# A change to a kernel

A Trainium2 kernel in raw Bass. Each change is traced through the code before it is run; then its result is given, and at the end why.

## The inputs

The reference program's inputs, by name, type and shape:

~~~text
x: float32 [16, 256, 512]
ctx_1024: float32 [16, 256, 512]
g_xattn: float32 [1]
g_ffn: float32 [1]
L0_xattn_Wq: float32 [512, 512]
L0_xattn_Wkv: float32 [512, 1024]
L0_ffn_gate_w: float32 [512, 8]
L0_ffn_gate_b: float32 [8]
L0_ffn_w1: float32 [8, 512, 512]
L0_ffn_b1: float32 [8, 512]
L0_ffn_w2: float32 [8, 512, 512]
L0_ffn_b2: float32 [8, 512]
L0_ffn_w3: float32 [8, 512, 512]
L0_ffn_b3: float32 [8, 512]
~~~

## The kernel

This version passes the check below. Parts that the changes do not touch are left out, as marked.

~~~python
from contextlib import ExitStack
import numpy as np
import concourse.bass as bass
from concourse import mybir
F32 = mybir.dt.float32
F32R = mybir.dt.float32r
I32 = mybir.dt.int32
U32 = mybir.dt.uint32
ALU = mybir.AluOpType
ACT = mybir.ActivationFunctionType
AX_X = mybir.AxisListType.X
P = 128
B, S, D, E = 16, 256, 512, 8
TOK = B * S
TOPK = 2
DC = D // P
RC = S // P
TILE = 256
TH = TILE // P
NT_MIN = TOK * TOPK // TILE
NT = NT_MIN + E - 1
REGION = TOK
NSLOT = E * REGION
EPS = 1e-5
SCALE = 1.0 / float(np.sqrt(D))
def need(eng, sem, value):
    if not isinstance(value, int) or value > 0:
        eng.wait_ge(sem, value)
def exists(m, count):
    return not isinstance(m, int) or 0 <= m < count
def pipeline(eng, body, first, loop_first, loop_end, end):
    for i in range(first, loop_first):
        body(i)
    with eng.Fori(loop_first, loop_end) as i:
        body(i)
    for i in range(loop_end, end):
        body(i)
BATCHES = (-2, 3, B - 3, B + 2)
AHEAD = 4
def tile_pipeline(eng, body, tiles):
    for j in range(-AHEAD, 2):
        body(j, AHEAD + 1)
    with eng.Fori(2, tiles - AHEAD) as j:
        body(j, AHEAD + 1)
    for left in range(AHEAD, 0, -1):
        body(tiles - left, left)
def has_tile(j, ahead, left):
    return ahead < left and (not isinstance(j, int) or j + ahead >= 0)
def flamingo_block(nc, x, ctx_t, g_xattn, g_ffn, wq_t, wk_t, wv, gate_w, gate_b,
                   w1, w2, w3, b1, b2, b3, out, xn2_dram, slot_tok, slot_w):
    x_v = x.rearrange("b (c p) d -> b p c d", p=P)
    out_v = out.rearrange("b (c p) d -> b p c d", p=P)
# ... lines 53 to 55 left out
    with ExitStack() as ctx:
        def sem(name):
            return ctx.enter_context(nc.semaphore(name))
        def alloc(stack, name, shape, dt):
            return stack.enter_context(nc.sbuf_tensor(name, shape, dt))
# ... lines 61 to 63 left out
        tg_attn = alloc(ctx, "tg_attn", [P, 1], F32)
        tg_ffn = alloc(ctx, "tg_ffn", [P, 1], F32)
        g_raw = alloc(ctx, "g_raw", [P, 2], F32)
        iota_i = alloc(ctx, "iota_i", [P, E], I32)
        ebase_i = alloc(ctx, "ebase_i", [P, E], I32)
        jidx_i = alloc(ctx, "jidx_i", [P, NT], I32)
        iota_e = alloc(ctx, "iota_e", [P, E], F32)
# ... lines 71 to 79 left out
        with ExitStack() as tmp:
            alloc(tmp, "x_head_room", [P, 2 * RC * D], F32)
            wq_raw = alloc(tmp, "wq_raw", [P, DC, D], F32)
            wk_raw = alloc(tmp, "wk_raw", [P, DC, D], F32)
            wv_raw = alloc(tmp, "wv_raw", [P, DC, D], F32)
            wq_hi = alloc(tmp, "wq_hi", [P, DC, D], F32R)
            wq_lo = alloc(tmp, "wq_lo", [P, DC, D], F32R)
            wk_hi = alloc(tmp, "wk_hi", [P, DC, D], F32R)
            wk_lo = alloc(tmp, "wk_lo", [P, DC, D], F32R)
        x_all = alloc(ctx, "x_all", [P, B, RC, D], F32)
        with ExitStack() as ph:
# ... lines 91 to 94 left out
            c_raw = alloc(ph, "c_raw", [P, DC, S], F32)
            c_hi = alloc(ph, "c_hi", [P, DC, S], F32R)
            c_lo = alloc(ph, "c_lo", [P, DC, S], F32R)
            xn = alloc(ph, "xn", [P, RC, D], F32)
            xt_hi = alloc(ph, "xt_hi", [P, DC, S], F32R)
            xt_lo = alloc(ph, "xt_lo", [P, DC, S], F32R)
            qa_hi = alloc(ph, "qa_hi", [P, DC, S], F32R)
# ... lines 102 to 180 left out
        bank = [ctx.enter_context(nc.psum_tensor(f"bank{n}", [P, 512], F32)) for n in range(8)]
        bS = bank[0]
        bQ = [bank[1], bank[2]]
        bV = [bank[3], bank[4]]
        bG = [bank[5], bank[6]]
# ... lines 186 to 189 left out
        R_LOGIT = bR[0:E, 0:S]
        R_IND = bR[0:2 * E, 0:S]
        R_PROB = bR[:, 256:256 + RC * E]
        R_RANK = bR[:, 288:288 + RC * E]
        R_TOT = bR[:, 304:304 + RC * E]
# ... lines 195 to 201 left out
        s_wq_in = [sem(f"s_wq_in{n}") for n in range(DC)]
        s_wk_in = [sem(f"s_wk_in{n}") for n in range(DC)]
        s_wv_in = sem("s_wv_in")
        s_wq_hi, s_wk_hi, s_wv_hi, s_gw_hi = sem("s_wq_hi"), sem("s_wk_hi"), sem("s_wv_hi"), sem("s_gw_hi")
        s_wq_lo, s_wk_lo, s_wv_lo, s_gw_lo = sem("s_wq_lo"), sem("s_wk_lo"), sem("s_wv_lo"), sem("s_gw_lo")
        a_mm, a_his, a_los = sem("a_mm"), sem("a_his"), sem("a_los")
        x_in, c_in = sem("x_in"), sem("c_in")
        ln1_stat, ln1_small, xn_ready = sem("ln1_stat"), sem("ln1_small"), sem("xn_ready")
        ln2_stat, ln2_small, xn2_ready = sem("ln2_stat"), sem("ln2_small"), sem("xn2_ready")
        c_his, c_los = sem("c_his"), sem("c_los")
        tx_done, xt_his, xt_los = sem("tx_done"), sem("xt_his"), sem("xt_los")
        qa_done, qa_his, qa_los = sem("qa_done"), sem("qa_his"), sem("qa_los")
        sc_done, nbias_ready, exp_done = sem("sc_done"), sem("nbias_ready"), sem("exp_done")
        tp_done, pt_his, pt_los = sem("tp_done"), sem("pt_his"), sem("pt_los")
        v_done, v_his, v_los = sem("v_done"), sem("v_his"), sem("v_los")
        pv_done, coef_ready, x2_done, xn2_out = sem("pv_done"), sem("coef_ready"), sem("x2_done"), sem("xn2_out")
        tg_done, gt_his, gt_los = sem("tg_done"), sem("gt_his"), sem("gt_los")
# ... lines 219 to 237 left out
        NTOP, NSTEP, NTAB = 9, 9, 15
        waited = {name: sem(f"waited_{name}") for name in ("sp", "act", "pool", "dve", "pe")}
        def wait_alone(eng, name):
            eng.sem_inc(waited[name], 1)
        def tiles_in_use(eng):
            eng.wait_ge(table_step, NTAB)
            return eng.value_load(extra[0:1, 0:1], min_val=0, max_val=NT - NT_MIN) + NT_MIN
        block = ctx.enter_context(nc.Block())
        @block.sync
        def _(sp):
# ... lines 248 to 250 left out
            sp.dma_start(x_all[:, 0], x_v[0]).then_inc(x_in, 16)
            sp.dma_start(g_raw[:, 0:1], g_xattn.rearrange("(a n) -> a n", a=1).broadcast_to([P, 1])).then_inc(s_small, 16)
            sp.dma_start(g_raw[:, 1:2], g_ffn.rearrange("(a n) -> a n", a=1).broadcast_to([P, 1])).then_inc(s_small, 16)
            sp.dma_start(gw_raw[:], gate_w).then_inc(s_small, 16)
            sp.dma_start(gb[:], gate_b.rearrange("(e n) -> e n", n=1)).then_inc(s_small, 16)
            sp.dma_start(wv_raw[:], wv).then_inc(s_wv_in, 16)
            sp.wait_ge(s_zero, 1)
            sp.dma_start(slot_tok.rearrange("(p n) a -> p (n a)", p=P), zeros[:].bitcast(U32)).then_inc(s_zero_dma, 16)
            sp.dma_start(slot_w.rearrange("(p n) a -> p (n a)", p=P), zeros[:]).then_inc(s_zero_dma, 16)
            def batch(b):
                if exists(b + 1, B):
                    need(sp, c_los, b + 1)
                    sp.dma_start(c_raw[:], ctx_t[b + 1] if isinstance(b, int) else
                                 ctx_t[bass.ds(b + 1, 1)].rearrange("a p c s -> (a p) c s")).then_inc(c_in, 16)
                if exists(b + 3, B):
                    need(sp, x_in, (b + 3) * 16)
                    if isinstance(b, int) and b + 3 == 2:
                        sp.wait_ge(a_mm, DC)
                        sp.wait_ge(s_wv_lo, 1)
                    sp.dma_start(x_all[:, bass.ds(b + 3, 1)], x_v[bass.ds(b + 3, 1)].rearrange("a p c d -> p a c d")
                                 ).then_inc(x_in, 16)
                if exists(b - 1, B):
                    need(sp, xn2_ready, RC * b)
                    sp.dma_start(xn2_v[bass.ds(b - 1, 1)].rearrange("a p c d -> p a c d"),
                                 xn2[:].rearrange("p (a c) d -> p a c d", a=1)).then_inc(xn2_out, 16)
            pipeline(sp, batch, *BATCHES)
            tiles = tiles_in_use(sp)
            def load_w(n, m):
                need(sp, w_los[n], m)
                wait_alone(sp, "sp")
                e = sp.value_load(table[0:1, bass.ds(m, 1), 0:1], min_val=0, max_val=E - 1)
                sp.dma_start(w_raw[n][:], w_dram[n][bass.ds(e, 1)].rearrange("a p c d -> (a p) c d")
                             ).then_inc(w_in[n], 16)
            def load_b(n, m):
                wait_alone(sp, "sp")
                e = sp.value_load(table[0:1, bass.ds(m, 1), 0:1], min_val=0, max_val=E - 1)
                sp.dma_start(bias[n][:], b_dram[n][bass.ds(e, 1)].rearrange("a p c -> (a p) c")
                             ).then_inc(b_in[n], 16)
# ... lines 289 to 294 left out
            def tile(j, left):
                if has_tile(j, 1, left):
                    if not isinstance(j, int) or j + 1 > 0:
                        load_w(2, j + 1)
                    need(sp, relu_done[1], DC * (j + 1))
                    load_b(1, j + 1)
                if has_tile(j, 2, left):
                    if not isinstance(j, int) or j + 2 > 0:
                        load_w(1, j + 2)
                    need(sp, relu_done[0], DC * (j + 2))
                    load_b(0, j + 2)
                if has_tile(j, 3, left):
                    if not isinstance(j, int) or j + 3 > 0:
                        load_w(0, j + 3)
                if has_tile(j, 1, left):
                    need(sp, part_done, j + 1)
                    load_b(2, j + 1)
                    wait_alone(sp, "sp")
                    r = sp.value_load(table[0:1, bass.ds(j + 1, 1), 1:2], min_val=0, max_val=NSLOT - TILE)
                    sp.dma_start(wb[:], slot_w[bass.ds(r, TILE)].rearrange("n a -> a n").broadcast_to([P, TILE])
                                 ).then_inc(wb_in, 16)
                if has_tile(j, 4, left) and (not isinstance(j, int) or j + 4 > 0):
                    load_idx(j + 4)
# ... lines 318 to 331 left out
        def _(pool):
# ... lines 333 to 345 left out
            pool.iota(jidx_i[:], pattern=[[1, NT]], base=0, channel_multiplier=0).then_inc(s_iota, 1)
            pool.iota(tokall[:], pattern=[[P, B * RC]], base=0, channel_multiplier=1).then_inc(s_iota, 1)
            pool.wait_ge(s_pool_const, 5)
            def small_ln(mv, rn, done, m):
                wait_alone(pool, "pool")
                pool.tensor_scalar(rn[:, 0, :], mv[:, :, 1], EPS, None, ALU.add).then_inc(done, 1)
                pool.tensor_scalar(rn[:, 2, :], mv[:, :, 0], -1.0, None, ALU.mult).then_inc(done, 1)
                pool.wait_ge(done, 4 * m + 2)
                pool.tensor_tensor(rn[:, 1, :], rn[:, 0, :], mhalf[:], ALU.pow).then_inc(done, 1)
                pool.wait_ge(done, 4 * m + 3)
                pool.tensor_tensor(rn[:, 3, :], rn[:, 2, :], rn[:, 1, :], ALU.mult).then_inc(done, 1)
            def batch(b):
                if exists(b + 2, B):
                    need(pool, ln1_stat, RC * (b + 3))
                    need(pool, xn_ready, RC * (b + 2))
                    small_ln(mv1, rn1, ln1_small, b + 2)
                if exists(b - 2, B):
                    need(pool, slot_step, NSTEP * (b - 1))
                    if isinstance(b, int) and b == 2:
                        pool.wait_ge(s_zero_dma, 32)
                    wait_alone(pool, "pool")
                    for n in range(RC * TOPK):
                        pool.indirect_dma_start(slot_tok, bass.IndirectOffsetOnAxis(ap=slot_u[:, n:n + 1], axis=0),
                                                tok_u[:, n // TOPK:n // TOPK + 1], None).then_inc(tok_sent, 16)
                    for n in range(RC * TOPK):
                        pool.indirect_dma_start(slot_w, bass.IndirectOffsetOnAxis(ap=slot_u[:, n:n + 1], axis=0),
                                                w_out[:, n:n + 1], None).then_inc(w_sent, 16)
                if exists(b + 1, B):
                    need(pool, c_his, b + 2)
                    pool.tensor_tensor(c_lo[:], c_raw[:], c_hi[:].bitcast(F32), ALU.subtract).then_inc(c_los, 1)
                if exists(b, B):
                    need(pool, ln2_stat, RC * (b + 1))
                    need(pool, xn2_ready, RC * b)
                    small_ln(mv2, rn2, ln2_small, b)
            pipeline(pool, batch, *BATCHES)
            pool.wait_ge(xn2_out, 16 * B)
            def tile(j, left):
                if has_tile(j, 0, left):
                    for k in range(2):
                        pool.wait_ge(h_his[1], 2 * j + k + 1)
                        pool.tensor_tensor(h_lo[1][:, 2 * k:2 * k + 2], h[1][:, 2 * k:2 * k + 2],
                                           h_hi[1][:, 2 * k:2 * k + 2].bitcast(F32), ALU.subtract).then_inc(h_los[1], 1)
                if has_tile(j, 1, left):
                    for k in range(2):
                        pool.wait_ge(h_his[0], 2 * (j + 1) + k + 1)
                        pool.tensor_tensor(h_lo[0][:, 2 * k:2 * k + 2], h[0][:, 2 * k:2 * k + 2],
                                           h_hi[0][:, 2 * k:2 * k + 2].bitcast(F32), ALU.subtract).then_inc(h_los[0], 1)
                if has_tile(j, 3, left):
                    need(pool, idx_in, 16 * (j + 4))
                    need(pool, te_done, 2 * (j + 3))
                    wait_alone(pool, "pool")
                    for t in range(TH):
                        pool.indirect_dma_start(xg[:, t], None, xn2_dram,
                                                bass.IndirectOffsetOnAxis(ap=idx[:, t:t + 1], axis=0)
                                                ).then_inc(gathered, 16)
# ... lines 401 to 406 left out
        def _(act):
            def batch(b):
                if exists(b, B):
                    need(act, nbias_ready, 2 * (b + 1))
                    need(act, tp_done, b)
                    for c in range(RC):
                        act.activation(pexp[:, c], bS[:, c * S:(c + 1) * S], ACT.Exp, bias=nbias[:, c:c + 1],
                                       scale=SCALE, accum_out=ssum[:, c:c + 1]).then_inc(exp_done, 1)
                if exists(b + 1, B):
                    for k in range(2):
                        need(act, tx_done, 2 * (b + 1) + k + 1)
                        need(act, qa_done, 2 * (b + 1))
                        act.activation(xt_hi[:, 2 * k:2 * k + 2], bQ[k][:].rearrange("p (c s) -> p c s", c=2),
                                       ACT.Copy).then_inc(xt_his, 1)
                if exists(b + 2, B):
                    need(act, ln1_small, 4 * (b + 3))
                    need(act, tx_done, 2 * (b + 2))
                    for c in range(RC):
                        act.activation(xn[:, c], x_all[:, bass.ds(b + 2, 1), c].rearrange("p a d -> p (a d)"),
                                       ACT.Identity, bias=rn1[:, 3, c:c + 1], scale=rn1[:, 1, c:c + 1]
                                       ).then_inc(xn_ready, 1)
                if exists(b, B):
                    need(act, pv_done, 2 * b)
                    for k in range(RC):
                        need(act, v_done, 2 * b + k + 1)
                        act.activation(v_hi[:, k], bV[k][:], ACT.Copy).then_inc(v_his, 1)
                    need(act, tp_done, b + 1)
                    act.activation(pt_hi[:], bS[:].rearrange("p (c s) -> p c s", c=RC), ACT.Copy).then_inc(pt_his, 1)
                if exists(b - 1, B):
                    need(act, gate_done, b - 1)
                    for k in range(2):
                        need(act, tg_done, 2 * (b - 1) + k + 1)
                        act.activation(gt_hi[:, 2 * k:2 * k + 2], bG[k][:].rearrange("p (c s) -> p c s", c=2),
                                       ACT.Copy).then_inc(gt_his, 1)
                if exists(b + 1, B):
                    need(act, c_in, 16 * (b + 2))
                    need(act, v_done, 2 * (b + 1))
                    act.activation(c_hi[:], c_raw[:], ACT.Copy).then_inc(c_his, 1)
                    need(act, sc_done, b + 1)
                    for k in range(2):
                        need(act, qa_done, 2 * (b + 1) + k + 1)
                        act.activation(qa_hi[:, 2 * k:2 * k + 2], bQ[k][:].rearrange("p (c s) -> p c s", c=2),
                                       ACT.Copy).then_inc(qa_his, 1)
                if exists(b - 1, B):
                    need(act, gmax_ready, 2 * b)
                    act.activation(gexp[:], logit[:], ACT.Exp, bias=gmax[:, 1:2], accum_out=gsum[:, 0:1]
                                   ).then_inc(gexp_done, 1)
                if exists(b, B):
                    need(act, ln2_small, 4 * (b + 1))
                    need(act, tg_done, 2 * b)
                    need(act, xn2_out, 16 * b)
                    for c in range(RC):
                        act.activation(xn2[:, c], x_all[:, bass.ds(b, 1), c].rearrange("p a d -> p (a d)"),
                                       ACT.Identity, bias=rn2[:, 3, c:c + 1], scale=rn2[:, 1, c:c + 1]
                                       ).then_inc(xn2_ready, 1)
            for n in range(DC):
                act.wait_ge(s_wq_in[n], 16)
                act.activation(wq_hi[:, n], wq_raw[:, n], ACT.Copy).then_inc(s_wq_hi, 1)
            batch(-2)
            act.wait_ge(s_wv_in, 16)
            act.activation(wv_hi[:], wv_raw[:], ACT.Copy).then_inc(s_wv_hi, 1)
            for n in range(DC):
                act.wait_ge(a_mm, n + 1)
                act.activation(a_hi[:, n], bA[n][:], ACT.Copy).then_inc(a_his, 1)
            act.wait_ge(s_small, 64)
            act.activation(tg_attn[:], g_raw[:, 0:1], ACT.Tanh).then_inc(s_tanh, 1)
            act.activation(tg_ffn[:], g_raw[:, 1:2], ACT.Tanh).then_inc(s_tanh, 1)
            act.activation(gw_hi[:], gw_raw[:], ACT.Copy).then_inc(s_gw_hi, 1)
            pipeline(act, batch, -1, *BATCHES[1:])
            def split_w(n, m):
                act.wait_ge(w_in[n], 16 * (m + 1))
                need(act, l_done[n], 2 * m)
                act.activation(w_hi[n][:], w_raw[n][:], ACT.Copy).then_inc(w_his[n], 1)
            def relu(n, m):
                act.wait_ge(b_in[n], 16 * (m + 1))
# ... lines 482 to 487 left out
            def tile(j, left):
                if has_tile(j, 0, left):
                    split_w(2, j)
                    relu(1, j)
                if has_tile(j, 1, left):
                    split_w(1, j + 1)
                    relu(0, j + 1)
                if has_tile(j, 2, left):
                    split_w(0, j + 2)
                    need(act, l_done[0], 2 * (j + 2))
                    for k in range(2):
                        act.wait_ge(te_done, 2 * (j + 2) + k + 1)
                        act.activation(et_hi[:, 2 * k:2 * k + 2], bT[k][:].rearrange("p (c s) -> p c s", c=2),
                                       ACT.Copy).then_inc(et_his, 1)
# ... lines 502 to 507 left out
        def _(dve):
# ... lines 509 to 514 left out
            def stats(src_batch, st, mv, done, step_sem_base):
                wait_alone(dve, "dve")
                for c in range(RC):
                    dve.bn_stats(st[:, c], x_all[:, bass.ds(src_batch, 1), c].rearrange("p a d -> p (a d)")
                                 ).then_inc(bn_step, 1)
                dve.wait_ge(bn_step, step_sem_base + RC)
                wait_alone(dve, "dve")
                for c in range(RC):
                    dve.bn_aggr(mv[:, c], st[:, c]).then_inc(done, 1)
            def low(dst, src, hi, done):
                dve.tensor_tensor(dst, src, hi.bitcast(F32), ALU.subtract).then_inc(done, 1)
            def two(bk):
                return bk[:].rearrange("p (c s) -> p c s", c=2)
            def batch(b):
                if exists(b, B):
                    need(dve, sc_done, b + 1)
                    dve.tensor_reduce(smax[:], bS[:].rearrange("p (c s) -> p c s", c=RC), AX_X, ALU.max
                                      ).then_inc(nbias_ready, 1)
                    dve.wait_ge(nbias_ready, 2 * b + 1)
                    dve.tensor_scalar(nbias[:], smax[:], -SCALE, None, ALU.mult).then_inc(nbias_ready, 1)
                if exists(b + 2, B):
                    need(dve, x_in, 16 * (b + 3))
                    need(dve, ln1_small, 4 * (b + 2))
                    stats(b + 2, st1, mv1, ln1_stat, bn_before(b + 2, True))
                if exists(b + 1, B):
                    for k in range(2):
                        need(dve, xt_his, 2 * (b + 1) + k + 1)
                        low(xt_lo[:, 2 * k:2 * k + 2], two(bQ[k]), xt_hi[:, 2 * k:2 * k + 2], xt_los)
                if exists(b - 2, B):
                    m = b - 2
                    need(dve, rank_done, m + 1)
                    dve.tensor_copy(ind16[:, bass.ds(m * S, S)], R_IND).then_inc(slot_step, 1)
                    dve.tensor_tensor(base[:, 1], base[:, 0], R_TOT[:, 0:E], ALU.add).then_inc(slot_step, 1)
                    dve.wait_ge(slot_step, NSTEP * m + 2)
                    dve.tensor_tensor(full[:].rearrange("p c e -> p (c e)"), R_RANK,
# ... lines 550 to 559 left out
                    dve.tensor_copy(slot_u[:], pos[:].rearrange("p c k -> p (c k)")).then_inc(slot_step, 1)
                    dve.tensor_copy(tok_u[:], tokall[:, bass.ds(m * RC, RC)]).then_inc(slot_step, 1)
                    dve.tensor_copy(w_out[:].rearrange("p (c k) -> p c k", c=RC), top[:, :, 0:TOPK]
                                    ).then_inc(slot_step, 1)
                if exists(b, B):
                    for k in range(RC):
                        need(dve, v_his, 2 * b + k + 1)
                        low(v_lo[:, k], bV[k][:], v_hi[:, k], v_los)
                    need(dve, pt_his, b + 1)
                    low(pt_lo[:], two(bS), pt_hi[:], pt_los)
                if exists(b - 1, B):
                    for k in range(2):
                        need(dve, gt_his, 2 * (b - 1) + k + 1)
                        low(gt_lo[:, 2 * k:2 * k + 2], two(bG[k]), gt_hi[:, 2 * k:2 * k + 2], gt_los)
                if exists(b + 1, B):
                    for k in range(2):
                        need(dve, qa_his, 2 * (b + 1) + k + 1)
# ... lines 577 to 603 left out
                if exists(b - 1, B):
# ... lines 605 to 623 left out
                    for r in range(2):
                        dve.tensor_tensor(ind2[:, :, r], oh[:, :, 0], oh[:, :, 1], ALU.add).then_inc(top_step, 1)
            def bn_before(m, first_norm):
                if first_norm:
                    seconds = m - 2 if not isinstance(m, int) else max(0, m - 2)
                    return RC * (m + seconds)
                firsts = m + 3 if not isinstance(m, int) else min(B, m + 3)
                return RC * (m + firsts)
            for n in range(DC):
                dve.wait_ge(s_wk_in[n], 16)
                dve.tensor_copy(wk_hi[:, n], wk_raw[:, n]).then_inc(s_wk_hi, 1)
                dve.wait_ge(s_wq_hi, n + 1)
                low(wq_lo[:, n], wq_raw[:, n], wq_hi[:, n], s_wq_lo)
                dve.wait_ge(s_wk_hi, n + 1)
                low(wk_lo[:, n], wk_raw[:, n], wk_hi[:, n], s_wk_lo)
            batch(-2)
            dve.wait_ge(s_wv_hi, 1)
            low(wv_lo[:], wv_raw[:], wv_hi[:], s_wv_lo)
            for n in range(DC):
                dve.wait_ge(a_his, n + 1)
                low(a_lo[:, n], bA[n][:], a_hi[:, n], a_los)
            dve.wait_ge(s_gw_hi, 1)
            low(gw_lo[:], gw_raw[:], gw_hi[:], s_gw_lo)
            dve.wait_ge(s_tanh, 2)
            pipeline(dve, batch, -1, *BATCHES[1:])
            step = [0]
            def link(ins):
                step[0] += 1
                ins.then_inc(table_step, 1)
                dve.wait_ge(table_step, step[0])
# ... lines 654 to 675 left out
            def split_w(n, m):
                dve.wait_ge(w_his[n], m + 1)
                low(w_lo[n][:], w_raw[n][:], w_hi[n][:], w_los[n])
            def h_high(n, m):
                need(dve, l_done[n + 1], 2 * m)
                for k in range(2):
                    dve.wait_ge(relu_done[n], DC * m + 2 * k + 2)
                    dve.tensor_copy(h_hi[n][:, 2 * k:2 * k + 2], h[n][:, 2 * k:2 * k + 2]).then_inc(h_his[n], 1)
            def tile(j, left):
                if has_tile(j, 0, left):
                    split_w(2, j)
                    h_high(1, j)
                if has_tile(j, 1, left):
                    split_w(1, j + 1)
                    h_high(0, j + 1)
                if has_tile(j, 2, left):
                    split_w(0, j + 2)
                    for k in range(2):
                        dve.wait_ge(et_his, 2 * (j + 2) + k + 1)
                        low(et_lo[:, 2 * k:2 * k + 2], two(bT[k]), et_hi[:, 2 * k:2 * k + 2], et_los)
                if has_tile(j, 0, left):
                    dve.wait_ge(b_in[2], 16 * (j + 1))
                    dve.wait_ge(wb_in, 16 * (j + 1))
                    dve.tensor_scalar(nb3[:], bias[2][:], -1.0, None, ALU.mult).then_inc(wsum_step, 1)
                    dve.tensor_reduce(wsum[:], wb[:], AX_X, ALU.add).then_inc(wsum_step, 1)
                    dve.wait_ge(wsum_step, 2 * j + 2)
                    for oc in range(DC):
                        if oc % 2 == 0:
                            dve.wait_ge(l_done[2], 2 * j + oc // 2 + 1)
                        z = bL[2][oc // 2][:, (oc % 2) * TILE:(oc % 2 + 1) * TILE]
                        dve.scalar_tensor_tensor(out=junk[:].rearrange("p (h t) -> p h t", h=TH),
                                                 in0=z.rearrange("p (h t) -> p h t", h=TH), scalar=nb3[:, oc:oc + 1],
                                                 in1=wb[:].rearrange("p (t h) -> p h t", h=TH),
                                                 op0=ALU.max, op1=ALU.mult,
                                                 accum_out=acc[:, oc:oc + 1]).then_inc(tail_small, 1)
                        dve.wait_ge(tail_small, DC * j + oc + 1)
                    dve.scalar_tensor_tensor(out=vparts[:, bass.ds(j, 1)].rearrange("p a c -> p (a c)"),
                                             in0=bias[2][:], scalar=wsum[:, 0:1], in1=acc[:],
                                             op0=ALU.mult, op1=ALU.add).then_inc(part_done, 1)
# ... lines 715 to 717 left out
            def vlink(ins):
                vstep[0] += 1
                ins.then_inc(v_step, 1)
                dve.wait_ge(v_step, vstep[0])
# ... lines 722 to 741 left out
        def _(pe):
            def split_product(out_ap, left, right, done=None):
                n = len(left[0])
                for i in range(n):
                    lh, ll, rh, rl = left[0][i], left[1][i], right[0][i], right[1][i]
                    pe.matmul(out_ap, lh, rh, start=(i == 0), stop=False)
                    pe.matmul(out_ap, lh, rl, start=False, stop=False)
                    last = pe.matmul(out_ap, ll, rh, start=False, stop=(i == n - 1))
                if done is not None:
                    last.then_inc(done, 1)
            def cols(hi, lo, a, width):
                return ([hi[:, c, a:a + width] for c in range(hi.shape[1])],
                        [lo[:, c, a:a + width] for c in range(lo.shape[1])])
            def transpose_rows(src, banks, done):
                for dc in range(DC):
                    for c in range(RC):
                        last = pe.transpose(banks[dc // 2][:, (dc % 2) * S + c * P:(dc % 2) * S + (c + 1) * P],
                                            src[:, c, dc * P:(dc + 1) * P], ident[:])
                    if dc % 2 == 1:
                        last.then_inc(done, 1)
# ... lines 762 to 775 left out
            def batch(b):
                if exists(b, B):
                    need(pe, qa_los, 2 * (b + 1))
                    need(pe, c_los, b + 1)
                    need(pe, pt_los, b)
                    for c in range(RC):
                        split_product(bS[:, c * S:(c + 1) * S], cols(qa_hi, qa_lo, c * P, P), cols(c_hi, c_lo, 0, S),
                                      sc_done if c == RC - 1 else None)
                if exists(b + 1, B):
                    need(pe, xn_ready, RC * (b + 2))
                    need(pe, qa_los, 2 * (b + 1))
                    transpose_rows(xn, bQ, tx_done)
                if exists(b - 2, B):
                    need(pe, top_step, NTOP * (b - 1))
                    ind = ind2[:, :, 0]
                    pe.matmul(R_RANK, tri[:], ind, start=True, stop=True)
                    pe.matmul(R_TOT, ones[:], ind, start=True, stop=True)
                    for c in range(RC):
                        last = pe.transpose(bR[0:2 * E, c * P:(c + 1) * P],
                                            ind2[:, c].rearrange("p r e -> p (r e)"), ident[:])
                    last.then_inc(rank_done, 1)
                if exists(b, B):
                    need(pe, x2_done, 2 * b)
                    for c in range(RC):
                        split_product(bV[c][:], cols(c_hi, c_lo, c * P, P), cols(wv_hi, wv_lo, 0, D), v_done)
                    need(pe, exp_done, RC * (b + 1))
                    for k in range(RC):
                        for c in range(RC):
                            last = pe.transpose(bS[:, k * S + c * P:k * S + (c + 1) * P],
                                                pexp[:, c, k * P:(k + 1) * P], ident[:])
                    last.then_inc(tp_done, 1)
                if exists(b - 1, B):
                    need(pe, xn2_ready, RC * b)
                    need(pe, gt_los, 2 * (b - 1))
                    transpose_rows(xn2, bG, tg_done)
                if exists(b + 1, B):
                    need(pe, xt_los, 2 * (b + 2))
                    for n in range(DC):
                        split_product(bQ[n // 2][:, (n % 2) * S:(n % 2 + 1) * S], cols(a_hi, a_lo, n * P, P),
                                      cols(xt_hi, xt_lo, 0, S), qa_done if n % 2 == 1 else None)
                if exists(b - 1, B):
                    need(pe, gt_los, 2 * b)
                    need(pe, slot_step, NSTEP * (b - 2) + 4)
                    split_product(R_LOGIT, cols(gw_hi, gw_lo, 0, E), cols(gt_hi, gt_lo, 0, S), gate_done)
                if exists(b, B):
                    need(pe, pt_los, b + 1)
                    need(pe, v_los, 2 * (b + 1))
                    for c in range(RC):
                        split_product(bV[c][:], cols(pt_hi, pt_lo, c * P, P), cols(v_hi, v_lo, 0, D), pv_done)
                if exists(b - 1, B):
                    need(pe, probs_ready, b)
                    wait_alone(pe, "pe")
                    for c in range(RC):
                        last = pe.transpose(R_PROB[:, c * E:(c + 1) * E], probs[:, c * P:(c + 1) * P],
                                            ident[0:E, 0:E])
                    last.then_inc(pt8_done, 1)
            pipeline(pe, batch, *BATCHES)
            def layer(n, m, src_hi, src_lo):
                for oc in range(DC):
                    split_product(bL[n][oc // 2][:, (oc % 2) * TILE:(oc % 2 + 1) * TILE],
                                  cols(w_hi[n], w_lo[n], oc * P, P), cols(src_hi, src_lo, 0, TILE),
                                  l_done[n] if oc % 2 == 1 else None)
            def tile(j, left):
                if has_tile(j, 0, left):
                    need(pe, w_los[1], j + 1)
                    need(pe, h_los[0], 2 * (j + 1))
                    need(pe, relu_done[1], DC * j)
                    layer(1, j, h_hi[0], h_lo[0])
                if has_tile(j, 1, left):
                    need(pe, w_los[0], j + 2)
                    need(pe, et_los, 2 * (j + 2))
                    need(pe, relu_done[0], DC * (j + 1))
                    layer(0, j + 1, et_hi, et_lo)
                if has_tile(j, 2, left):
                    need(pe, gathered, 16 * TH * (j + 3))
                    need(pe, et_los, 2 * (j + 2))
                    transpose_rows(xg, bT, te_done)
                if has_tile(j, 0, left):
                    need(pe, w_los[2], j + 1)
                    need(pe, h_los[1], 2 * (j + 1))
                    need(pe, part_done, j)
                    layer(2, j, h_hi[1], h_lo[1])
# ... lines 858 to 871 left out
def _chunks(a):
    lead = a.shape[:-2]
    a = a.reshape(*lead, a.shape[-2] // P, P, a.shape[-1])
    return np.ascontiguousarray(np.swapaxes(a, -3, -2))
def kernel(x, ctx_1024, g_xattn, g_ffn, L0_xattn_Wq, L0_xattn_Wkv, L0_ffn_gate_w, L0_ffn_gate_b,
# ... lines 877 to 879 left out
    wkv = np.asarray(L0_xattn_Wkv)
    arrays = {
        "x": np.ascontiguousarray(x),
        "ctx_t": _chunks(np.swapaxes(np.asarray(ctx_1024), 1, 2)),
        "g_xattn": np.ascontiguousarray(g_xattn),
        "g_ffn": np.ascontiguousarray(g_ffn),
        "wq_t": _chunks(np.asarray(L0_xattn_Wq).T),
# ... lines 887 to 898 left out
    args = [nc.dram_tensor(f"in_{k}", a.shape, F32, kind="ExternalInput").ap() for k, a in arrays.items()]
    out = nc.dram_tensor("out", (B, S, D), F32, kind="ExternalOutput").ap()
    xn2_dram = nc.dram_tensor("xn2_dram", (TOK, D), F32).ap()
    slot_tok = nc.dram_tensor("slot_tok", (NSLOT, 1), U32).ap()
    slot_w = nc.dram_tensor("slot_w", (NSLOT, 1), F32).ap()
# ... lines 904 to 907 left out
~~~

## The check

Each version is built for the chip and then run in the instruction-level simulator with its race detector on. The run must end, and the outputs must be finite and agree with the reference within bounds. A version can fail by a data race, a semaphore race, a deadlock, NaN or inf, wrong values, a read of memory that it has not written, or a refusal by the build. The simulator fills memory that was never written with NaN and refuses most reads of bytes that still belong to an earlier tile.

## Change 1, to the kernel above

~~~diff
--- before.py
+++ after.py
@@ -35,7 +35,7 @@
         body(i)
     for i in range(loop_end, end):
         body(i)
-BATCHES = (-2, 3, B - 3, B + 2)
+BATCHES = (-1, 3, B - 3, B + 2)
 AHEAD = 4
 def tile_pipeline(eng, body, tiles):
     for j in range(-AHEAD, 2):
@@ -46,7 +46,7 @@
         body(tiles - left, left)
 def has_tile(j, ahead, left):
     return ahead < left and (not isinstance(j, int) or j + ahead >= 0)
-def flamingo_block(nc, x, ctx_t, g_xattn, g_ffn, wq_t, wk_t, wv, gate_w, gate_b,
+def flamingo_block(nc, x, x_t, ctx_t, g_xattn, g_ffn, wq_t, wk_t, wv, gate_w, gate_b,
                    w1, w2, w3, b1, b2, b3, out, xn2_dram, slot_tok, slot_w):
     x_v = x.rearrange("b (c p) d -> b p c d", p=P)
     out_v = out.rearrange("b (c p) d -> b p c d", p=P)
@@ -81,6 +81,8 @@
             alloc(tmp, "x_head_room", [P, 2 * RC * D], F32)
             wq_raw = alloc(tmp, "wq_raw", [P, DC, D], F32)
             wk_raw = alloc(tmp, "wk_raw", [P, DC, D], F32)
+            wq_mean = alloc(tmp, "wq_mean", [P, DC, 2], F32)
+            wq_c = alloc(tmp, "wq_c", [P, DC, D], F32)
             wv_raw = alloc(tmp, "wv_raw", [P, DC, D], F32)
             wq_hi = alloc(tmp, "wq_hi", [P, DC, D], F32R)
             wq_lo = alloc(tmp, "wq_lo", [P, DC, D], F32R)
@@ -95,7 +97,7 @@
             c_raw = alloc(ph, "c_raw", [P, DC, S], F32)
             c_hi = alloc(ph, "c_hi", [P, DC, S], F32R)
             c_lo = alloc(ph, "c_lo", [P, DC, S], F32R)
-            xn = alloc(ph, "xn", [P, RC, D], F32)
+            xt_raw = alloc(ph, "xt_raw", [P, DC, S], F32)
             xt_hi = alloc(ph, "xt_hi", [P, DC, S], F32R)
             xt_lo = alloc(ph, "xt_lo", [P, DC, S], F32R)
             qa_hi = alloc(ph, "qa_hi", [P, DC, S], F32R)
@@ -206,10 +208,11 @@
         s_wq_lo, s_wk_lo, s_wv_lo, s_gw_lo = sem("s_wq_lo"), sem("s_wk_lo"), sem("s_wv_lo"), sem("s_gw_lo")
         a_mm, a_his, a_los = sem("a_mm"), sem("a_his"), sem("a_los")
         x_in, c_in = sem("x_in"), sem("c_in")
-        ln1_stat, ln1_small, xn_ready = sem("ln1_stat"), sem("ln1_small"), sem("xn_ready")
+        ln1_stat, ln1_small, xt_in = sem("ln1_stat"), sem("ln1_small"), sem("xt_in")
+        s_wq_sum, s_wq_mean, s_wq_c = sem("s_wq_sum"), sem("s_wq_mean"), sem("s_wq_c")
         ln2_stat, ln2_small, xn2_ready = sem("ln2_stat"), sem("ln2_small"), sem("xn2_ready")
         c_his, c_los = sem("c_his"), sem("c_los")
-        tx_done, xt_his, xt_los = sem("tx_done"), sem("xt_his"), sem("xt_los")
+        xt_his, xt_los = sem("xt_his"), sem("xt_los")
         qa_done, qa_his, qa_los = sem("qa_done"), sem("qa_his"), sem("qa_los")
         sc_done, nbias_ready, exp_done = sem("sc_done"), sem("nbias_ready"), sem("exp_done")
         tp_done, pt_his, pt_los = sem("tp_done"), sem("pt_his"), sem("pt_los")
@@ -257,6 +260,7 @@
             sp.wait_ge(s_zero, 1)
             sp.dma_start(slot_tok.rearrange("(p n) a -> p (n a)", p=P), zeros[:].bitcast(U32)).then_inc(s_zero_dma, 16)
             sp.dma_start(slot_w.rearrange("(p n) a -> p (n a)", p=P), zeros[:]).then_inc(s_zero_dma, 16)
+            sp.dma_start(xt_raw[:], x_t[0]).then_inc(xt_in, 16)
             def batch(b):
                 if exists(b + 1, B):
                     need(sp, c_los, b + 1)
@@ -273,6 +277,11 @@
                     need(sp, xn2_ready, RC * b)
                     sp.dma_start(xn2_v[bass.ds(b - 1, 1)].rearrange("a p c d -> p a c d"),
                                  xn2[:].rearrange("p (a c) d -> p a c d", a=1)).then_inc(xn2_out, 16)
+                if exists(b + 2, B) and not (isinstance(b, int) and b + 2 == 0):
+                    need(sp, xt_los, b + 2)
+                    sp.dma_start(xt_raw[:], x_t[b + 2] if isinstance(b, int) else
+                                 x_t[bass.ds(b + 2, 1)].rearrange("a p c s -> (a p) c s")).then_inc(xt_in, 16)
+            batch(-2)
             pipeline(sp, batch, *BATCHES)
             tiles = tiles_in_use(sp)
             def load_w(n, m):
@@ -346,19 +355,23 @@
             pool.iota(jidx_i[:], pattern=[[1, NT]], base=0, channel_multiplier=0).then_inc(s_iota, 1)
             pool.iota(tokall[:], pattern=[[P, B * RC]], base=0, channel_multiplier=1).then_inc(s_iota, 1)
             pool.wait_ge(s_pool_const, 5)
-            def small_ln(mv, rn, done, m):
+            def inverse_deviation(mv, rn, done, m):
                 wait_alone(pool, "pool")
                 pool.tensor_scalar(rn[:, 0, :], mv[:, :, 1], EPS, None, ALU.add).then_inc(done, 1)
-                pool.tensor_scalar(rn[:, 2, :], mv[:, :, 0], -1.0, None, ALU.mult).then_inc(done, 1)
+                pool.wait_ge(done, 4 * m + 1)
+                pool.tensor_tensor(rn[:, 1, :], rn[:, 0, :], mhalf[:], ALU.pow).then_inc(done, 1)
                 pool.wait_ge(done, 4 * m + 2)
-                pool.tensor_tensor(rn[:, 1, :], rn[:, 0, :], mhalf[:], ALU.pow).then_inc(done, 1)
-                pool.wait_ge(done, 4 * m + 3)
-                pool.tensor_tensor(rn[:, 3, :], rn[:, 2, :], rn[:, 1, :], ALU.mult).then_inc(done, 1)
+                wait_alone(pool, "pool")
             def batch(b):
-                if exists(b + 2, B):
-                    need(pool, ln1_stat, RC * (b + 3))
-                    need(pool, xn_ready, RC * (b + 2))
-                    small_ln(mv1, rn1, ln1_small, b + 2)
+                if exists(b + 1, B):
+                    need(pool, ln1_stat, RC * (b + 2))
+                    need(pool, exp_done, RC * (b + 1))
+                    inverse_deviation(mv1, rn1, ln1_small, b + 1)
+                    pool.tensor_scalar(rn1[:, 2, :], rn1[:, 1, :], SCALE, None, ALU.mult).then_inc(ln1_small, 1)
+                    pool.tensor_scalar(rn1[:, 3, :], rn1[:, 1, :], -SCALE, None, ALU.mult).then_inc(ln1_small, 1)
+                if exists(b + 1, B):
+                    need(pool, c_his, b + 2)
+                    pool.tensor_tensor(c_lo[:], c_raw[:], c_hi[:].bitcast(F32), ALU.subtract).then_inc(c_los, 1)
                 if exists(b - 2, B):
                     need(pool, slot_step, NSTEP * (b - 1))
                     if isinstance(b, int) and b == 2:
@@ -370,13 +383,13 @@
                     for n in range(RC * TOPK):
                         pool.indirect_dma_start(slot_w, bass.IndirectOffsetOnAxis(ap=slot_u[:, n:n + 1], axis=0),
                                                 w_out[:, n:n + 1], None).then_inc(w_sent, 16)
-                if exists(b + 1, B):
-                    need(pool, c_his, b + 2)
-                    pool.tensor_tensor(c_lo[:], c_raw[:], c_hi[:].bitcast(F32), ALU.subtract).then_inc(c_los, 1)
                 if exists(b, B):
                     need(pool, ln2_stat, RC * (b + 1))
                     need(pool, xn2_ready, RC * b)
-                    small_ln(mv2, rn2, ln2_small, b)
+                    inverse_deviation(mv2, rn2, ln2_small, b)
+                    pool.tensor_scalar(rn2[:, 2, :], mv2[:, :, 0], -1.0, None, ALU.mult).then_inc(ln2_small, 1)
+                    pool.wait_ge(ln2_small, 4 * b + 3)
+                    pool.tensor_tensor(rn2[:, 3, :], rn2[:, 2, :], rn2[:, 1, :], ALU.mult).then_inc(ln2_small, 1)
             pipeline(pool, batch, *BATCHES)
             pool.wait_ge(xn2_out, 16 * B)
             def tile(j, left):
@@ -411,25 +424,21 @@
                     need(act, tp_done, b)
                     for c in range(RC):
                         act.activation(pexp[:, c], bS[:, c * S:(c + 1) * S], ACT.Exp, bias=nbias[:, c:c + 1],
-                                       scale=SCALE, accum_out=ssum[:, c:c + 1]).then_inc(exp_done, 1)
+                                       scale=rn1[:, 2, c:c + 1], accum_out=ssum[:, c:c + 1]).then_inc(exp_done, 1)
                 if exists(b + 1, B):
-                    for k in range(2):
-                        need(act, tx_done, 2 * (b + 1) + k + 1)
-                        need(act, qa_done, 2 * (b + 1))
-                        act.activation(xt_hi[:, 2 * k:2 * k + 2], bQ[k][:].rearrange("p (c s) -> p c s", c=2),
-                                       ACT.Copy).then_inc(xt_his, 1)
-                if exists(b + 2, B):
-                    need(act, ln1_small, 4 * (b + 3))
-                    need(act, tx_done, 2 * (b + 2))
-                    for c in range(RC):
-                        act.activation(xn[:, c], x_all[:, bass.ds(b + 2, 1), c].rearrange("p a d -> p (a d)"),
-                                       ACT.Identity, bias=rn1[:, 3, c:c + 1], scale=rn1[:, 1, c:c + 1]
-                                       ).then_inc(xn_ready, 1)
+                    act.wait_ge(xt_in, 16 * (b + 2))
+                    need(act, qa_done, 2 * (b + 1))
+                    act.activation(xt_hi[:], xt_raw[:], ACT.Copy).then_inc(xt_his, 1)
                 if exists(b, B):
                     need(act, pv_done, 2 * b)
                     for k in range(RC):
                         need(act, v_done, 2 * b + k + 1)
                         act.activation(v_hi[:, k], bV[k][:], ACT.Copy).then_inc(v_his, 1)
+                if exists(b + 1, B):
+                    need(act, c_in, 16 * (b + 2))
+                    need(act, v_done, 2 * (b + 1))
+                    act.activation(c_hi[:], c_raw[:], ACT.Copy).then_inc(c_his, 1)
+                if exists(b, B):
                     need(act, tp_done, b + 1)
                     act.activation(pt_hi[:], bS[:].rearrange("p (c s) -> p c s", c=RC), ACT.Copy).then_inc(pt_his, 1)
                 if exists(b - 1, B):
@@ -439,9 +448,6 @@
                         act.activation(gt_hi[:, 2 * k:2 * k + 2], bG[k][:].rearrange("p (c s) -> p c s", c=2),
                                        ACT.Copy).then_inc(gt_his, 1)
                 if exists(b + 1, B):
-                    need(act, c_in, 16 * (b + 2))
-                    need(act, v_done, 2 * (b + 1))
-                    act.activation(c_hi[:], c_raw[:], ACT.Copy).then_inc(c_his, 1)
                     need(act, sc_done, b + 1)
                     for k in range(2):
                         need(act, qa_done, 2 * (b + 1) + k + 1)
@@ -460,9 +466,10 @@
                                        ACT.Identity, bias=rn2[:, 3, c:c + 1], scale=rn2[:, 1, c:c + 1]
                                        ).then_inc(xn2_ready, 1)
             for n in range(DC):
-                act.wait_ge(s_wq_in[n], 16)
-                act.activation(wq_hi[:, n], wq_raw[:, n], ACT.Copy).then_inc(s_wq_hi, 1)
-            batch(-2)
+                act.wait_ge(s_wq_mean, n + 1)
+                act.activation(wq_c[:, n], wq_raw[:, n], ACT.Identity, bias=wq_mean[:, n, 1:2]).then_inc(s_wq_c, 1)
+                act.wait_ge(s_wq_c, n + 1)
+                act.activation(wq_hi[:, n], wq_c[:, n], ACT.Copy).then_inc(s_wq_hi, 1)
             act.wait_ge(s_wv_in, 16)
             act.activation(wv_hi[:], wv_raw[:], ACT.Copy).then_inc(s_wv_hi, 1)
             for n in range(DC):
@@ -472,7 +479,7 @@
             act.activation(tg_attn[:], g_raw[:, 0:1], ACT.Tanh).then_inc(s_tanh, 1)
             act.activation(tg_ffn[:], g_raw[:, 1:2], ACT.Tanh).then_inc(s_tanh, 1)
             act.activation(gw_hi[:], gw_raw[:], ACT.Copy).then_inc(s_gw_hi, 1)
-            pipeline(act, batch, -1, *BATCHES[1:])
+            pipeline(act, batch, *BATCHES)
             def split_w(n, m):
                 act.wait_ge(w_in[n], 16 * (m + 1))
                 need(act, l_done[n], 2 * m)
@@ -531,15 +538,24 @@
                     dve.tensor_reduce(smax[:], bS[:].rearrange("p (c s) -> p c s", c=RC), AX_X, ALU.max
                                       ).then_inc(nbias_ready, 1)
                     dve.wait_ge(nbias_ready, 2 * b + 1)
-                    dve.tensor_scalar(nbias[:], smax[:], -SCALE, None, ALU.mult).then_inc(nbias_ready, 1)
-                if exists(b + 2, B):
-                    need(dve, x_in, 16 * (b + 3))
-                    need(dve, ln1_small, 4 * (b + 2))
-                    stats(b + 2, st1, mv1, ln1_stat, bn_before(b + 2, True))
+                    need(dve, ln1_small, 4 * (b + 1))
+                    dve.tensor_tensor(nbias[:], smax[:], rn1[:, 3, :], ALU.mult).then_inc(nbias_ready, 1)
                 if exists(b + 1, B):
+                    need(dve, x_in, 16 * (b + 2))
+                    need(dve, ln1_small, 4 * (b + 1))
+                    stats(b + 1, st1, mv1, ln1_stat, bn_before(b + 1, True))
+                    need(dve, xt_his, b + 2)
+                    low(xt_lo[:], xt_raw[:], xt_hi[:], xt_los)
+                if exists(b, B):
+                    for k in range(RC):
+                        need(dve, v_his, 2 * b + k + 1)
+                        low(v_lo[:, k], bV[k][:], v_hi[:, k], v_los)
+                    need(dve, pt_his, b + 1)
+                    low(pt_lo[:], two(bS), pt_hi[:], pt_los)
+                if exists(b - 1, B):
                     for k in range(2):
-                        need(dve, xt_his, 2 * (b + 1) + k + 1)
-                        low(xt_lo[:, 2 * k:2 * k + 2], two(bQ[k]), xt_hi[:, 2 * k:2 * k + 2], xt_los)
+                        need(dve, gt_his, 2 * (b - 1) + k + 1)
+                        low(gt_lo[:, 2 * k:2 * k + 2], two(bG[k]), gt_hi[:, 2 * k:2 * k + 2], gt_los)
                 if exists(b - 2, B):
                     m = b - 2
                     need(dve, rank_done, m + 1)
@@ -561,16 +577,6 @@
                     dve.tensor_copy(tok_u[:], tokall[:, bass.ds(m * RC, RC)]).then_inc(slot_step, 1)
                     dve.tensor_copy(w_out[:].rearrange("p (c k) -> p c k", c=RC), top[:, :, 0:TOPK]
                                     ).then_inc(slot_step, 1)
-                if exists(b, B):
-                    for k in range(RC):
-                        need(dve, v_his, 2 * b + k + 1)
-                        low(v_lo[:, k], bV[k][:], v_hi[:, k], v_los)
-                    need(dve, pt_his, b + 1)
-                    low(pt_lo[:], two(bS), pt_hi[:], pt_los)
-                if exists(b - 1, B):
-                    for k in range(2):
-                        need(dve, gt_his, 2 * (b - 1) + k + 1)
-                        low(gt_lo[:, 2 * k:2 * k + 2], two(bG[k]), gt_hi[:, 2 * k:2 * k + 2], gt_los)
                 if exists(b + 1, B):
                     for k in range(2):
                         need(dve, qa_his, 2 * (b + 1) + k + 1)
@@ -625,18 +631,25 @@
                         dve.tensor_tensor(ind2[:, :, r], oh[:, :, 0], oh[:, :, 1], ALU.add).then_inc(top_step, 1)
             def bn_before(m, first_norm):
                 if first_norm:
-                    seconds = m - 2 if not isinstance(m, int) else max(0, m - 2)
+                    seconds = m - 1 if not isinstance(m, int) else max(0, m - 1)
                     return RC * (m + seconds)
-                firsts = m + 3 if not isinstance(m, int) else min(B, m + 3)
+                firsts = m + 2 if not isinstance(m, int) else min(B, m + 2)
                 return RC * (m + firsts)
+            def wq_minus_mean(n):
+                dve.wait_ge(s_wq_in[n], 16)
+                dve.tensor_reduce(wq_mean[:, n, 0:1], wq_raw[:, n], AX_X, ALU.add).then_inc(s_wq_sum, 1)
+                dve.wait_ge(s_wq_sum, n + 1)
+                dve.tensor_scalar(wq_mean[:, n, 1:2], wq_mean[:, n, 0:1], -1.0 / D, None, ALU.mult).then_inc(s_wq_mean, 1)
+            wq_minus_mean(0)
             for n in range(DC):
+                if n + 1 < DC:
+                    wq_minus_mean(n + 1)
                 dve.wait_ge(s_wk_in[n], 16)
                 dve.tensor_copy(wk_hi[:, n], wk_raw[:, n]).then_inc(s_wk_hi, 1)
                 dve.wait_ge(s_wq_hi, n + 1)
-                low(wq_lo[:, n], wq_raw[:, n], wq_hi[:, n], s_wq_lo)
+                low(wq_lo[:, n], wq_c[:, n], wq_hi[:, n], s_wq_lo)
                 dve.wait_ge(s_wk_hi, n + 1)
                 low(wk_lo[:, n], wk_raw[:, n], wk_hi[:, n], s_wk_lo)
-            batch(-2)
             dve.wait_ge(s_wv_hi, 1)
             low(wv_lo[:], wv_raw[:], wv_hi[:], s_wv_lo)
             for n in range(DC):
@@ -645,7 +658,7 @@
             dve.wait_ge(s_gw_hi, 1)
             low(gw_lo[:], gw_raw[:], gw_hi[:], s_gw_lo)
             dve.wait_ge(s_tanh, 2)
-            pipeline(dve, batch, -1, *BATCHES[1:])
+            pipeline(dve, batch, *BATCHES)
             step = [0]
             def link(ins):
                 step[0] += 1
@@ -781,10 +794,10 @@
                     for c in range(RC):
                         split_product(bS[:, c * S:(c + 1) * S], cols(qa_hi, qa_lo, c * P, P), cols(c_hi, c_lo, 0, S),
                                       sc_done if c == RC - 1 else None)
-                if exists(b + 1, B):
-                    need(pe, xn_ready, RC * (b + 2))
-                    need(pe, qa_los, 2 * (b + 1))
-                    transpose_rows(xn, bQ, tx_done)
+                if exists(b, B):
+                    need(pe, x2_done, 2 * b)
+                    for c in range(RC):
+                        split_product(bV[c][:], cols(c_hi, c_lo, c * P, P), cols(wv_hi, wv_lo, 0, D), v_done)
                 if exists(b - 2, B):
                     need(pe, top_step, NTOP * (b - 1))
                     ind = ind2[:, :, 0]
@@ -795,9 +808,6 @@
                                             ind2[:, c].rearrange("p r e -> p (r e)"), ident[:])
                     last.then_inc(rank_done, 1)
                 if exists(b, B):
-                    need(pe, x2_done, 2 * b)
-                    for c in range(RC):
-                        split_product(bV[c][:], cols(c_hi, c_lo, c * P, P), cols(wv_hi, wv_lo, 0, D), v_done)
                     need(pe, exp_done, RC * (b + 1))
                     for k in range(RC):
                         for c in range(RC):
@@ -809,7 +819,8 @@
                     need(pe, gt_los, 2 * (b - 1))
                     transpose_rows(xn2, bG, tg_done)
                 if exists(b + 1, B):
-                    need(pe, xt_los, 2 * (b + 2))
+                    need(pe, xt_los, b + 2)
+                    need(pe, qa_los, 2 * (b + 1))
                     for n in range(DC):
                         split_product(bQ[n // 2][:, (n % 2) * S:(n % 2 + 1) * S], cols(a_hi, a_lo, n * P, P),
                                       cols(xt_hi, xt_lo, 0, S), qa_done if n % 2 == 1 else None)
@@ -880,6 +891,7 @@
     wkv = np.asarray(L0_xattn_Wkv)
     arrays = {
         "x": np.ascontiguousarray(x),
+        "x_t": _chunks(np.swapaxes(np.asarray(x), 1, 2)),
         "ctx_t": _chunks(np.swapaxes(np.asarray(ctx_1024), 1, 2)),
         "g_xattn": np.ascontiguousarray(g_xattn),
         "g_ffn": np.ascontiguousarray(g_ffn),
~~~

### Trace

1. Hunks in diff order.
- `BATCHES` starts at -1. The signature gains `x_t`.
- `tmp` gains `wq_mean` [P, DC, 2] and `wq_c` [P, DC, D].
- `ph`: `xn` becomes `xt_raw`, same bytes per partition.
- Semaphores: `xt_in`, `s_wq_sum`, `s_wq_mean`, `s_wq_c` are new; `xn_ready` and `tx_done` go.
- SP: a first `xt_raw` load, one load per batch, and an explicit `batch(-2)`.
- Pool: `inverse_deviation` replaces `small_ln`; `rn1` rows 2 and 3 become ±SCALE times the inverse deviation; the `c_lo` subtract moves up.
- ACT: Exp scale is `rn1[:, 2]`; `xt_hi` comes from `xt_raw`; `c_hi` moves up; `wq_c` is made before `wq_hi`.
- DVE: `nbias` uses `rn1[:, 3]`; statistics run one batch ahead; `xt_lo` is one instruction; blocks move; `bn_before` offsets change; `wq_minus_mean` is added.
- PE: x transposes go; the V product moves up; the Q product waits on `xt_los` at `b + 2` and on `qa_los`.
- Host: array `x_t`.

2. Batch bounds. ACT and DVE formerly called `batch(-2)` and then the pipeline from -1; now they start at -1. At b = -1 the `b + 1` arms handle item 0. SP still needs b = -2 for x item 1 and calls it explicitly. At b = -2 the `xt_raw` arm is skipped by `b + 2 == 0`, item 0 having been loaded already. No item is lost.

3. `xt_raw` chain. SP loads item 0 (`xt_in` = 16). ACT at b = -1 waits 16 and writes `xt_hi`; DVE waits `xt_his` 1 and writes `xt_lo`, raising `xt_los` to 1. SP at b = -1 waits `xt_los` 1, then loads item 1 (32). At b = 5: ACT waits 112, DVE waits 7, and SP waits 7 before loading item 7. Last load: b = 13, item 15. DVE's wait on `xt_his` puts the ACT read before the reload, and SP's wait on `xt_los` covers the DVE read. Only one load is in flight, so the mixed-completion hazard that the Trainium skill (DMA: Bandwidth & Descriptors) describes for a shared semaphore does not arise.

4. `xt_hi` reuse: ACT waits `qa_done` 2(b+1), the full product of item b. DVE's `xt_lo` follows `xt_his` b+2, which ACT raised after that wait. Covered.

5. Pool counts. Item m: row 0 gives 4m+1, which is waited; pow gives 4m+2, which is waited; two more give 4m+4. Rows 2 and 3 of `rn1` read row 1 after that wait. For `rn2`, row 2 gives 4m+3, which is waited, and then the product gives 4m+4. Four per item both ways, as the readers expect.

6. `rn1` lifetime: DVE reads row 3 after `ln1_small` 4(b+1); ACT reads row 2 after `nbias_ready`, which follows. Pool overwrites for item b+1 only after `exp_done` RC(b+1), which follows both reads. `mv1` is rewritten after `ln1_small` 4(b+1). Ordered.

7. Could the new order deadlock? At steady b, DVE `nbias` needs the Pool result of batch b-1, which needs the DVE statistics of b-1. DVE `xt_lo` needs ACT after Exp of b, which needs `nbias` of the same batch, issued earlier. SP's `xt_in` for that item came in its batch b-1. PE's Q product needs `xt_los` b+2 and the previous `qa_los`, from DVE batch b-1. At b = -1 SP issues c item 0 before the `a_mm` gate. No cycle appears.

8. V moved above the transposes of `pexp`: `c_lo` is covered by the `c_los` wait of the score product, and `bV` by `x2_done` 2b. ACT rewrites `c_hi` after `v_done` 2(b+1), later on PE than the score product; the Trainium skill (TensorE) states that matmuls complete in program order. Closed.

9. `bn_step` bases. Item m of the first norm follows m firsts and m-1 seconds; for item 0 the count is 0, for item 5 it is 2·(5+4) = 18. Second norm of item m at batch m: firsts through m+1, so m+2. Consistent with the one-batch lead.

10. `wq_c` chain: sum, wait n+1, mean, ACT waits `s_wq_mean` n+1, writes `wq_c`, waits `s_wq_c` n+1, writes `wq_hi`. DVE reads `wq_c` after `s_wq_hi`. At n = 0 DVE has already issued the mean for 1. Every byte is written first. The axis is right too: `wq_t` has the input dimension in the free axis.

11. Do the two new `tmp` tensors still fit where `tmp` was laid? `tmp` closes before `x_all` is allocated, so both start at the same place; the name `x_head_room` and the gate at `b + 3 == 2` confirm the sharing. `x_all` is 16·2·512·4 = 65536 bytes per partition. Old `tmp`: head room 8192 plus seven tensors of 8192 = 65536, an exact fit. New `tmp`: 65536 + 32 + 8192 = 73760. It now runs 8224 bytes past the end of `x_all`.

12. Offsets: `wq_raw` 8192, `wk_raw` 16384, `wq_mean` 24576, `wq_c` 24608, `wv_raw` 32800, `wq_hi` 40992, `wq_lo` 49184, `wk_hi` 57376 to 65568, `wk_lo` 65568 to 73760. `ph` opens after `x_all`, at 65536. So the tail of `wk_hi` and all of `wk_lo` lie under the first `ph` tensors. Lines 91 to 94 are left out, so which names come first is not shown. Tensors of the weight phase that must outlive `tmp`, and whose allocation is not printed, include `wv_hi`, `wv_lo`, `a_hi`, `a_lo`, each DC·D·4 = 8192 bytes.

13. Does some wait order those writers after the last use of `wk_lo`?
- `wv_hi`: ACT waits only `s_wv_in` 16 after its own `wq_hi` loop. DVE writes `wk_lo[:, 3]` after `s_wq_hi` 4 and `s_wk_hi` 4, unordered with that ACT write, and PE reads `wk_lo` later.
- `wv_lo`: DVE waits `s_wv_hi` 1, not `a_mm`, while PE reads `wk_lo`.
- `a_hi[:, 0]`: ACT waits `a_mm` 1. Products for banks 1 to 3 still read `wk_hi[:, 3]`, whose last 32 bytes are at 65536 to 65568.
- `a_lo`: follows `a_his` n+1 only, with the same exposure.

The gate `sp.wait_ge(a_mm, DC)` protects only x loads into `x_all`, which no longer spans all of `tmp`.

14. Forecast. The semaphore chains close. The overrun is fixed by byte counts, and each likely first `ph` tensor has a writer that nothing orders against the reads or writes of `wk_hi` or `wk_lo`. Wrong values would also follow, but the race detector should meet the unordered pair first. The residue of doubt is the unseen order in lines 91 to 94.

Verdict before the run: it fails with a data race (chance of passing: 7 in 100).

### Result

The version read memory that it had not written, or went out of bounds.

~~~text
RuntimeError: Attempt to read data for sbuf tensor wk_hi (id: 33) accessed memory that's potentially conflicting with
  - a_hi (line 60, 
~~~

## Trying a fix

Steps 11 to 13 found it: `wq_mean` and `wq_c` push `tmp` 8224 bytes past `x_all`. The cut message names step 13's third pair: `wk_hi`'s last 32 bytes are read where `a_hi` (id 33 is `wk_hi`; line 60 is `alloc`) lies. `tmp` must again be 65536 bytes.

~~~diff
--- before.py
+++ after.py
@@ -62,4 +62,5 @@
         tri = alloc(ctx, "tri", [P, P], F32)
         ones = alloc(ctx, "ones", [P, P], F32)
+        wq_mean = alloc(ctx, "wq_mean", [P, DC, 2], F32)
         tg_attn = alloc(ctx, "tg_attn", [P, 1], F32)
         tg_ffn = alloc(ctx, "tg_ffn", [P, 1], F32)
@@ -82,6 +83,4 @@
             wq_raw = alloc(tmp, "wq_raw", [P, DC, D], F32)
             wk_raw = alloc(tmp, "wk_raw", [P, DC, D], F32)
-            wq_mean = alloc(tmp, "wq_mean", [P, DC, 2], F32)
-            wq_c = alloc(tmp, "wq_c", [P, DC, D], F32)
             wv_raw = alloc(tmp, "wv_raw", [P, DC, D], F32)
             wq_hi = alloc(tmp, "wq_hi", [P, DC, D], F32R)
@@ -468,7 +467,7 @@
             for n in range(DC):
                 act.wait_ge(s_wq_mean, n + 1)
-                act.activation(wq_c[:, n], wq_raw[:, n], ACT.Identity, bias=wq_mean[:, n, 1:2]).then_inc(s_wq_c, 1)
+                act.activation(wq_raw[:, n], wq_raw[:, n], ACT.Identity, bias=wq_mean[:, n, 1:2]).then_inc(s_wq_c, 1)
                 act.wait_ge(s_wq_c, n + 1)
-                act.activation(wq_hi[:, n], wq_c[:, n], ACT.Copy).then_inc(s_wq_hi, 1)
+                act.activation(wq_hi[:, n], wq_raw[:, n], ACT.Copy).then_inc(s_wq_hi, 1)
             act.wait_ge(s_wv_in, 16)
             act.activation(wv_hi[:], wv_raw[:], ACT.Copy).then_inc(s_wv_hi, 1)
@@ -648,5 +647,5 @@
                 dve.tensor_copy(wk_hi[:, n], wk_raw[:, n]).then_inc(s_wk_hi, 1)
                 dve.wait_ge(s_wq_hi, n + 1)
-                low(wq_lo[:, n], wq_c[:, n], wq_hi[:, n], s_wq_lo)
+                low(wq_lo[:, n], wq_raw[:, n], wq_hi[:, n], s_wq_lo)
                 dve.wait_ge(s_wk_hi, n + 1)
                 low(wk_lo[:, n], wk_raw[:, n], wk_hi[:, n], s_wk_lo)
~~~

`tmp` ends with `x_all` again. Centring in place is ordered: the DVE sum of `wq_raw[:, n]` precedes `s_wq_mean`, and both later reads follow the ACT write through `s_wq_c` and `s_wq_hi`. `wq_mean` adds 32 bytes per partition to `ctx`; the left-out allocations leave the total unknown, though such a small addition probably fits. A second fault in the reordered pipeline could still show, but the printed chains close. Chance of passing: 85 in 100.

The patched version passed the check.

The run confirms that the patched layout and the in-place centring pass; no chip run was made. The patch cures the fault: `ph` again starts above `tmp`. It gives up the uncentred copy of `wq_raw` and keeps 32 bytes per partition for the whole kernel. The cause says "`tmp` must again be 65536 bytes"; at most 65536 would do. The cut message names `wk_hi` and `a_hi` but gives no bytes: the 32 bytes come from step 12's offsets, and the exact start of `a_hi` stands in left-out lines.

## Why change 1 failed

The deciding rule is the check's: it refuses most reads of bytes that still belong to another tensor. Before change 1, `tmp` ended with `x_all`, so `ph` shared no byte with it and no wait was needed. On a chip the reads could also meet overwritten bytes (not run): nothing printed orders the later reads before the overwrite, and the Trainium skill (Architecture) calls unsynced access to the same memory a real hazard.

The trace in hindsight. Steps 11 to 13 reached the fault, down to `a_hi[:, 0]` and the 32 bytes of `wk_hi[:, 3]`. Step 14 then chose the wrong class: "the race detector should meet the unordered pair first". That order of checks was assumed. The check's own text names a refused read as a failure of its own, and the overlap in step 12 is what the message reports.

Step 13 lists candidates, and the result bears out only the third. If `a_hi` starts at 65536 it ends at 73728, so only the last 32 bytes of `wk_lo` could reach a following tensor. `wv_hi` and `wv_lo`, listed first, need not overlap at all. Its statement that products for banks 1 to 3 still read `wk_hi[:, 3]` rests on unprinted product code; the message makes it likely.

Step 8 misstates the move on PE: the V product already stood above the transposes of `pexp`, and the diff moves it above the ranking block of `b - 2`; its conclusion does not depend on this. The trace named no independent second fault. The overlap with `wk_lo` has the same cause and is gone in the patched version.

To carry over. When tensors are added to a temporary scope whose bytes are handed to a later tensor, add up the scope against that tensor's size; if the excess reaches tensors written under weaker waits, expect the simulator to report an ownership conflict and not necessarily a race.
